# Ternary weight quantiser reworked: in-place rounding on GpSimd, clipping on VectorE, and the order of GpSimd's work

A Trainium2 kernel in raw Bass, reviewed for correctness before it was run.

## The reference

~~~python
import numpy as np
import jax
import jax.numpy as jnp
def _softmax(x, axis=-1):
    return jax.nn.softmax(x, axis=axis)
def _gelu(x):
    return jax.nn.gelu(x, approximate=True)
def _silu(x):
    return jax.nn.silu(x)
def _sigmoid(x):
    return jax.nn.sigmoid(x)
def _layernorm(x, axis=-1, eps=1e-05):
    m = jnp.mean(x, axis=axis, keepdims=True)
    v = jnp.var(x, axis=axis, keepdims=True)
    return (x - m) / jnp.sqrt(v + eps)
def _scatter_add(tgt, idx, src, axis=0):
    return tgt.at[idx].add(src)
def _segment_sum(src, seg, n):
    return jax.ops.segment_sum(src, seg, n)
kernel_name = 'mk_xattn_ffn_d1_seqx_r4_86066b'
def setup_inputs(seed: int=0):
    np.random.seed(seed)
    _w = jnp.asarray
    def _rec_inputs():
        import jax
        import jax.numpy as jnp
        _rk = jax.random.key(seed)
        x = 7.22e-05 + 1 * jax.random.normal(jax.random.fold_in(_rk, 1), (4, 512, 512), jnp.float32)
        _lenS = 512 - jax.random.randint(jax.random.fold_in(_rk, 7), (4,), 0, max(1, 512 // 4) + 1, jnp.int32)
        _lenS2 = 512 - jax.random.randint(jax.random.fold_in(_rk, 8), (4,), 0, max(1, 512 // 4) + 1, jnp.int32)
        _ctx_1024P = jax.random.normal(jax.random.fold_in(_rk, 11), (4, 16, 256), jnp.float32)
        _ctx_1024c = jax.random.dirichlet(jax.random.fold_in(_rk, 511), 0.3 * jnp.ones((16,), jnp.float32), (4, 512))
        _ctx_1024t = jnp.einsum('bsk,bkd->bsd', _ctx_1024c, _ctx_1024P)
        _ctx_1024t = _ctx_1024t * jax.lax.rsqrt(jnp.mean(jnp.square(_ctx_1024t)) + 1e-12) * 0.953939
        ctx_1024 = 2.81802e-05 + 1.00001 * (_ctx_1024t + 0.3 * jax.random.normal(jax.random.fold_in(_rk, 611), (4, 512, 256), jnp.float32))
        return (x, ctx_1024)
    x, ctx_1024 = _rec_inputs()
    def _L0_xattn_setup():
        import jax, jax.numpy as jnp
        import numpy as np
        key = jax.random.key(seed)
        ks = jax.random.split(key, 6)
        B, L, N, C, D = (8, 128, 512, 256, 128)
        return {'teacher_logits': jax.random.normal(ks[0], (B, L, N), dtype=jnp.float32), 'teacher_features': jax.random.normal(ks[1], (B, N, C), dtype=jnp.float32), 'Wq': jax.random.normal(ks[2], (D, C), dtype=jnp.float32) * (1.0 / np.sqrt(C)), 'bq': jnp.zeros((D,), dtype=jnp.float32), 'Wk': jax.random.normal(ks[3], (D, C), dtype=jnp.float32) * (1.0 / np.sqrt(C)), 'bk': jnp.zeros((D,), dtype=jnp.float32)}
    _L0_xattn_all = _L0_xattn_setup()
    _L0_xattn_in = {k: v for k, v in _L0_xattn_all.items() if k in ('Wq', 'bq', 'Wk', 'bk')}
    del _L0_xattn_all
    def _L0_ffn_setup():
        import jax, jax.numpy as jnp
        import numpy as np
        EPS = 1e-08
        def _bit_quant(w):
            scale = jnp.maximum(jnp.mean(jnp.abs(w)), EPS)
            w_ternary = jnp.clip(jnp.round(w / scale), -1.0, 1.0)
            return w + jax.lax.stop_gradient(w_ternary - w)
        key = jax.random.key(seed)
        k = jax.random.split(key, 5)
        emb, dff = (512, 2048)
        B, S = (4, 512)
        x = jax.random.normal(k[0], (B, S, emb), dtype=jnp.float32)
        w1 = jax.random.normal(k[1], (dff, emb), dtype=jnp.float32) * 0.02
        b1 = jax.random.normal(k[2], (dff,), dtype=jnp.float32) * 0.02
        w2 = jax.random.normal(k[3], (emb, dff), dtype=jnp.float32) * 0.02
        b2 = jax.random.normal(k[4], (emb,), dtype=jnp.float32) * 0.02
        return {'x': x, 'w1': w1, 'b1': b1, 'w2': w2, 'b2': b2}
    _L0_ffn_all = _L0_ffn_setup()
    _L0_ffn_in = {k: v for k, v in _L0_ffn_all.items() if k in ('w1', 'b1', 'w2', 'b2')}
    del _L0_ffn_all
    return {'x': x, 'ctx_1024': ctx_1024, 'L0_xattn_Wq': _L0_xattn_in['Wq'], 'L0_xattn_bq': _L0_xattn_in['bq'], 'L0_xattn_Wk': _L0_xattn_in['Wk'], 'L0_xattn_bk': _L0_xattn_in['bk'], 'L0_ffn_w1': _L0_ffn_in['w1'], 'L0_ffn_b1': _L0_ffn_in['b1'], 'L0_ffn_w2': _L0_ffn_in['w2'], 'L0_ffn_b2': _L0_ffn_in['b2']}
def reference(x, ctx_1024, L0_xattn_Wq, L0_xattn_bq, L0_xattn_Wk, L0_xattn_bk, L0_ffn_w1, L0_ffn_b1, L0_ffn_w2, L0_ffn_b2):
    import jax
    import jax.numpy as jnp
    def _L0_xattn_ref(teacher_logits, teacher_features, Wq, bq, Wk, bk):
        import jax, jax.numpy as jnp
        import numpy as np
        query = jnp.einsum('bnc,dc->bnd', teacher_features, Wq) + bq
        key = jnp.einsum('bnc,dc->bnd', teacher_features, Wk) + bk
        energy = jnp.einsum('bnd,bmd->bnm', query, key)
        attention = jax.nn.softmax(energy, axis=-1)
        x_m = jnp.einsum('bln,bmn->blm', teacher_logits, attention)
        return x_m
    def _L0_ffn_ref(x, w1, b1, w2, b2):
        import jax, jax.numpy as jnp
        import numpy as np
        EPS = 1e-08
        def _bit_quant(w):
            scale = jnp.maximum(jnp.mean(jnp.abs(w)), EPS)
            w_ternary = jnp.clip(jnp.round(w / scale), -1.0, 1.0)
            return w + jax.lax.stop_gradient(w_ternary - w)
        w1q = _bit_quant(w1)
        w2q = _bit_quant(w2)
        h = jnp.einsum('bsd,fd->bsf', x, w1q) + b1
        h = jax.nn.gelu(h, approximate=False)
        return jnp.einsum('bsf,df->bsd', h, w2q) + b2
    x = x + _L0_xattn_ref(_layernorm(x, axis=-1), ctx_1024, L0_xattn_Wq, L0_xattn_bq, L0_xattn_Wk, L0_xattn_bk)
    x = x + _L0_ffn_ref(_layernorm(x, axis=-1), L0_ffn_w1, L0_ffn_b1, L0_ffn_w2, L0_ffn_b2)
    return x
_drawn_inputs = setup_inputs
def setup_inputs(seed=0):
    import zlib
    import numpy as np
    out = dict(_drawn_inputs(seed))
    spreads = {'L0_xattn_bq': (0.0, 0.1), 'L0_xattn_bk': (0.0, 2.0)}
    factors = {'L0_ffn_b1': 57.884, 'L0_ffn_b2': 64.0}
    for name, (base, spread) in spreads.items():
        noise = np.random.default_rng([zlib.crc32(name.encode()), seed]).standard_normal(out[name].shape)
        drawn = base * np.exp(spread * noise) if base else spread * noise
        out[name] = jnp.asarray(drawn.astype(out[name].dtype))
    for name, factor in factors.items():
        out[name] = (out[name] * factor).astype(out[name].dtype)
    return out
~~~

## The kernel before

This version passed the check below.

~~~python
from contextlib import ExitStack
import concourse.bass as bass
from concourse import mybir
from concourse.alu_op_type import AluOpType as ALU
ACT = mybir.ActivationFunctionType
AX = mybir.AxisListType
F32 = mybir.dt.float32
F16 = mybir.dt.float16
BF16 = mybir.dt.bfloat16
U8 = mybir.dt.uint8
I32 = mybir.dt.int32
LN_SCALE = 2.0 ** 10
PROB_SCALE = 2.0 ** 15
HIDDEN_TOP = 2.0 ** 14
LN_EPS = 1e-5
QUANT_EPS = 1e-8
def xattn_ffn(nc, x, ctx_in, Wq, bq, Wk, bk, w1, b1, w2, b2, out):
    B, L, D = x.shape
    C = ctx_in.shape[2]
    H = Wq.shape[0]
    F = w1.shape[0]
    P = 128
    NT = L // P
    NC = C // P
    ND = D // P
    NF = F // P
    Q = 4
    R = P // Q
    NCH = 8
    WN = F * D // P
    CH = WN // NCH
    assert ctx_in.shape[1] == L and D == L and H == P and D == ND * P
    with ExitStack() as stack:
        def sb(name, shape, dt=F32):
            return stack.enter_context(nc.sbuf_tensor(name, shape, dt))
        def sem(name):
            return stack.enter_context(nc.semaphore(name))
        x_sb = sb("x_sb", [P, B, NT, D])
        w1_raw = sb("w1_raw", [P, F // R, P])
        w2_raw = sb("w2_raw", [P, D // R, F // Q])
        w1T = sb("w1T", [P, NF, ND, P], F16)
        x2T = sb("x2T", [P, 2, B, ND, L], F16)
        scratch = sb("scratch", [P, 2, NT, D])
        probs = scratch[:, 0]
        xn = scratch[:, 1]
        x2n = sb("x2n", [P, NT, ND, P])
        W_raw = x2n[:, 0:2].rearrange("p a b c -> p a (b c)")[:, :, 0:C]
        ctx_sb = sb("ctx_sb", [P, NT, C])
        ctxT = sb("ctxT", [P, NC, L])
        qkT = sb("qkT", [P, 2, L])
        WT = sb("WT", [P, 2, NC, H])
        xnT = sb("xnT", [P, 2, ND, L], F16)
        probsT = sb("probsT", [P, 2, NT, L], F16)
        is_low = sb("is_low", [P, 2, CH], U8)
        tern = sb("tern", [P, CH], F16)
        abs_out = sb("abs_out", [P, CH], U8)
        x_out = sb("x_out", [P, D], U8)
        b2_sb = sb("b2_sb", [P, D])
        ident = sb("ident", [P, P])
        b1_rows = sb("b1_rows", [NF, P])
        b1_col = sb("b1_col", [P, NF])
        bqk = sb("bqk", [P, 2])
        h_scale = sb("h_scale", [P, NF])
        h_unscale = sb("h_unscale", [P, NF])
        bound = sb("bound", [P, NF])
        abs_sum = sb("abs_sum", [P, 2, NCH])
        abs_row = sb("abs_row", [P, 2])
        abs_all = sb("abs_all", [P, 2])
        cut = sb("cut", [P, 2, 2])
        stats = sb("stats", [P, NT, 6])
        mv = sb("mv", [P, NT, 2])
        var_eps = sb("var_eps", [P, NT])
        neg_mean = sb("neg_mean", [P, NT])
        xsum = sb("xsum", [P, NT])
        xsquare = sb("xsquare", [P, NT])
        rstd = sb("rstd", [P, NT])
        stats2 = sb("stats2", [P, NT, 6])
        mv2 = sb("mv2", [P, NT, 2])
        var_eps2 = sb("var_eps2", [P, NT])
        neg_mean2 = sb("neg_mean2", [P, NT])
        rstd2 = sb("rstd2", [P, NT])
        minus_half = sb("minus_half", [P, NT])
        row_max = sb("row_max", [P, NT])
        row_sum = sb("row_sum", [P, NT])
        row_inv = sb("row_inv", [P, NT])
        w1_flat = w1_raw[:].rearrange("p a b -> p (a b)")
        w2T = w1_flat[:, 0:WN // 2].bitcast(BF16).rearrange("p (k e) -> p k e", k=NF)
        gT_hi = w1_flat[:, WN // 2:WN].bitcast(F16).rearrange("p (k t) -> p k t", k=NF)
        gT_lo = scratch[:].rearrange("p a b c -> p (a b c)").bitcast(F16).rearrange("p (k t) -> p k t", k=NF)
        ps_t = [stack.enter_context(nc.psum_tensor(f"ps_t{i}", [P, L], F32)) for i in range(4)]
        ps_e = [stack.enter_context(nc.psum_tensor(f"ps_e{i}", [P, L], F32)) for i in range(4)]
        W_here, small_in = sem("W_here"), sem("small_in")
        ctx_here = sem("ctx_here")
        x_here = sem("x_here")
        w_here = [[sem(f"w{m + 1}_here{h}") for h in range(2)] for m in range(2)]
        b2_here, out_done = sem("b2_here"), sem("out_done")
        ident_zero, ident_done = sem("ident_zero"), sem("ident_done")
        neg_mean_done = sem("neg_mean_done")
        ln_step, rstd_done, xn_done = sem("ln_step"), sem("rstd_done"), sem("xn_done")
        ln2_step, rstd2_done, x2n_done = sem("ln2_step"), sem("rstd2_done"), sem("x2n_done")
        is_low_done = sem("is_low_done")
        probs_done = sem("probs_done")
        b2_added = sem("b2_added")
        abs_all_done = sem("abs_all_done")
        WT_ready, b1T_ready = sem("WT_ready"), sem("b1T_ready")
        ctxT_ready, qk_ready, scores_ready = sem("ctxT_ready"), sem("qk_ready"), sem("scores_ready")
        xnT_ready, probsT_ready, attn_ready = sem("xnT_ready"), sem("probsT_ready"), sem("attn_ready")
        x2T_ready, hidden_ready, y_ready = sem("x2T_ready"), sem("hidden_ready"), sem("y_ready")
        exp_done, abs_done = sem("exp_done"), sem("abs_done")
        xsum_done, xsquare_done = sem("xsum_done"), sem("xsquare_done")
        probsT_hi_done, xnT_hi_done, x2T_hi_done = sem("probsT_hi_done"), sem("xnT_hi_done"), sem("x2T_hi_done")
        gelu_done, gT_hi_done = sem("gelu_done"), sem("gT_hi_done")
        stats_done, mv_done = sem("stats_done"), sem("mv_done")
        stats2_done, mv2_done = sem("stats2_done"), sem("mv2_done")
        max_done, inv_done, x2_done, y_done = sem("max_done"), sem("inv_done"), sem("x2_done"), sem("y_done")
        abs_row_done, cut_half, cut_done = sem("abs_row_done"), sem("cut_half"), sem("cut_done")
        tern_done, turned_done = sem("tern_done"), sem("turned_done")
        bound_step, h_scale_done, w2T_done = sem("bound_step"), sem("h_scale_done"), sem("w2T_done")
        minus_half_done = sem("minus_half_done")
        bank_read = [sem(f"bank_read{j}") for j in range(4)]
        LAST = B - 1
        def before_step(b, j):
            if b == 0:
                return 1 if j < 2 else 2
            return 4 * b + (0 if j < 2 else 1)
        def n_ctx(b, j):
            return before_step(b, j)
        def n_xn(b, j):
            return before_step(b, j) + (1 if j < 2 and b < LAST else 0)
        def n_qk(b, s):
            return before_step(b, 2 + s) + 1
        def n_probs(b, j):
            return before_step(b, j) + (2 if b < LAST else 1)
        def n_x2(b, j):
            return before_step(b, j) + (3 if b < LAST else 2)
        BY_ACT = 2
        W1_PLAN = [[[], [], [], [], []], [[], [], [0], [], []], [[1], [], [2], [], []], [[3], [4], [5], [6], [7]]]
        def chunk_views(m, c):
            if m == 0:
                src = w1_raw[:].rearrange("p (q k) e -> p q k e", q=Q)[:, :, 2 * c:2 * c + 2]
                dst = w1T[:, 2 * c:2 * c + 2].rearrange("p k j (q r) -> p q (k j) r", q=Q)
            else:
                src = w2_raw[:].rearrange("p e (k c) -> p e k c", c=R)[:, :, 2 * c:2 * c + 2]
                dst = w2T[:, 2 * c:2 * c + 2].rearrange("p k (e r) -> p e k r", r=R)
            return src, dst
        def chunk_shape(m, flat):
            if m == 0:
                return flat.rearrange("p (q k e) -> p q k e", q=Q, k=2)
            return flat.rearrange("p (e k c) -> p e k c", k=2, c=R)
        XN_ORDER = (2, 3, 0, 1)
        AFTER_A = [before_step(LAST, j) + 3 for j in range(4)]
        GROUPS = NF // 4
        def n_hidden(b, g, j):
            first = isinstance(b, int) and b == 0
            return AFTER_A[j] + g if first else AFTER_A[j] + GROUPS * b + 1 + g
        N_X2_LAST = [AFTER_A[j] + GROUPS for j in range(4)]
        x_tiles = x.rearrange("b (t p) d -> b p t d", p=P)
        ctx_tiles = ctx_in.rearrange("b (t p) c -> b p t c", p=P)
        out_tiles = out.rearrange("b (t p) d -> b p t d", p=P)
        w_views = [w1.rearrange("(fb r) (q d) -> q r fb d", r=R, q=Q), w2.rearrange("(eb r) (q f) -> q r eb f", r=R, q=Q)]
        b1_view = b1.rearrange("(q k c) -> k q c", q=Q, k=NF)
        raws = [w1_raw, w2_raw]
        block = stack.enter_context(nc.Block())
        @block.sync
        def _(sp):
            def load_ctx(b):
                if b:
                    sp.wait_ge(ctxT_ready, NC * b)
                sp.dma_start(ctx_sb[:], ctx_tiles[b]).then_inc(ctx_here, 16)
            def load_x(b):
                if b:
                    sp.wait_ge(x_here, 16 * b)
                sp.dma_start(x_sb[:, b], x_tiles[b]).then_inc(x_here, 16)
            def load_w(m, h):
                n = raws[m].shape[1] // 2
                for q in range(Q):
                    sp.dma_start(raws[m][q * R:(q + 1) * R, h * n:(h + 1) * n, :],
                                 w_views[m][q, :, h * n:(h + 1) * n, :]).then_inc(w_here[m][h], 16)
            load_ctx(0)
            sp.dma_start(W_raw[:, 0, :], Wq).then_inc(W_here, 16)
            sp.dma_start(W_raw[:, 1, :], Wk).then_inc(W_here, 16)
            sp.dma_start(b1_rows[:].rearrange("k (q c) -> k q c", q=Q), b1_view).then_inc(small_in, 16)
            load_x(0)
            sp.dma_start(bqk[:, 0:1], bq.rearrange("(p a) -> p a", a=1)).then_inc(small_in, 16)
            sp.dma_start(bqk[:, 1:2], bk.rearrange("(p a) -> p a", a=1)).then_inc(small_in, 16)
            load_w(0, 0)
            load_ctx(1)
            load_x(1)
            load_w(0, 1)
            sp.dma_start(b2_sb[:], b2.rearrange("(a d) -> a d", a=1).to_broadcast([P, D])).then_inc(b2_here, 16)
            load_w(1, 0)
            load_ctx(2)
            load_x(2)
            load_w(1, 1)
            load_ctx(3)
            load_x(3)
            with sp.Fori(0, B) as b:
                for t in range(NT):
                    sp.wait_ge(y_done, NT * b + t + 1)
                    sp.dma_start(out_tiles[b, :, t], x_sb[:, b, t]).then_inc(out_done, 16)
            sp.wait_ge(out_done, 16 * B * NT)
        @block.gpsimd
        def _(pool):
            def inverse_std(b, mv_t, ready, ve, nm, step_done, r, r_done):
                pool.wait_ge(ready, NT * b + NT)
                nc.gpsimd.tensor_scalar(ve[:], mv_t[:, :, 1], LN_EPS, None, ALU.add).then_inc(step_done, 1)
                nc.gpsimd.tensor_scalar(nm[:], mv_t[:, :, 0], -1.0, None, ALU.mult).then_inc(step_done, 1)
                pool.wait_ge(step_done, 2 * b + 2)
                nc.gpsimd.tensor_tensor(r[:], ve[:], minus_half[:], ALU.pow).then_inc(r_done, 1)
                pool.wait_ge(r_done, b + 1)
            def inverse_std_of_sums(b):
                n = b - BY_ACT
                pool.wait_ge(xsum_done, NT * (n + 1))
                nc.gpsimd.tensor_scalar(neg_mean[:], xsum[:], -1.0 / D, 1.0, ALU.mult, ALU.mult).then_inc(neg_mean_done, 1)
                pool.wait_ge(xsquare_done, NT * (n + 1))
                nc.gpsimd.tensor_scalar(var_eps[:], xsquare[:], 1.0 / D, LN_EPS, ALU.mult, ALU.add).then_inc(ln_step, 1)
                pool.wait_ge(ln_step, 2 * BY_ACT + n + 1)
                nc.gpsimd.tensor_tensor(rstd[:], var_eps[:], minus_half[:], ALU.pow).then_inc(rstd_done, 1)
                pool.wait_ge(rstd_done, b + 1)
            def layernorm(b):
                if b < BY_ACT:
                    inverse_std(b, mv, mv_done, var_eps, neg_mean, ln_step, rstd, rstd_done)
                else:
                    inverse_std_of_sums(b)
                if b:
                    pool.wait_ge(xnT_ready, ND * b)
                for t in range(NT):
                    nc.gpsimd.tensor_scalar(xn[:, t], x_sb[:, b, t], neg_mean[:, t:t + 1], rstd[:, t:t + 1],
                                            ALU.add, ALU.mult).then_inc(xn_done, 1)
            def layernorm2(b):
                inverse_std(b, mv2, mv2_done, var_eps2, neg_mean2, ln2_step, rstd2, rstd2_done)
                if b:
                    pool.wait_ge(x2T_ready, ND * b)
                else:
                    pool.wait_ge(WT_ready, 1)
                for t in range(NT):
                    nc.gpsimd.tensor_scalar(x2n[:, t].rearrange("p j (q c) -> p q j c", q=Q),
                                            x_sb[:, b, t].rearrange("p (q j c) -> p q j c", q=Q, j=ND),
                                            neg_mean2[:, t:t + 1], rstd2[:, t:t + 1],
                                            ALU.add, ALU.mult).then_inc(x2n_done, 1)
            def normalise_probs(b):
                for t in range(NT):
                    pool.wait_ge(inv_done, NT * b + t + 1)
                    nc.gpsimd.tensor_scalar(probs[:, t], probs[:, t], row_inv[:, t:t + 1], PROB_SCALE,
                                            ALU.mult, ALU.mult).then_inc(probs_done, 1)
            def add_b2(b):
                if b == 0:
                    pool.wait_ge(b2_here, 16)
                for t in range(NT):
                    pool.wait_ge(x2n_done, NT * b + t + 1)
                    nc.gpsimd.tensor_tensor(x_sb[:, b, t], x_sb[:, b, t], b2_sb[:], ALU.add).then_inc(b2_added, 1)
            def weight_total(m):
                pool.wait_ge(abs_row_done, m + 1)
                nc.gpsimd.partition_all_reduce(abs_all[:, m:m + 1], abs_row[:, m:m + 1], P,
                                               bass.bass_isa.ReduceOp.add).then_inc(abs_all_done, 1)
            def mark_low(m, chunks):
                pool.wait_ge(cut_done, m + 1)
                for c in chunks:
                    n = NCH * m + c
                    if n >= 2:
                        pool.wait_ge(tern_done, n - 1)
                    src, _ = chunk_views(m, c)
                    nc.gpsimd.tensor_scalar(chunk_shape(m, is_low[:, n % 2]), src, cut[:, m, 1:2], None,
                                            ALU.is_lt).then_inc(is_low_done, 1)
            def unscale(c):
                pool.wait_ge(turned_done, NCH + c + 1)
                for k in (2 * c, 2 * c + 1):
                    nc.gpsimd.tensor_scalar(w2T[:, k], w2T[:, k], h_unscale[:, k:k + 1], 1.0,
                                            ALU.mult, ALU.mult).then_inc(w2T_done, 1)
            nc.gpsimd.memset(ident[:], 0.0).then_inc(ident_zero, 1)
            pool.wait_ge(ident_zero, 1)
            nc.gpsimd.affine_select(out=ident[:], in_=ident[:], compare_op=ALU.not_equal, fill=1.0, base=0,
                                    pattern=[[-1, P]], channel_multiplier=1).then_inc(ident_done, 1)
            pool.wait_ge(minus_half_done, 1)
            layernorm(0)
            normalise_probs(0)
            for b in range(B):
                if b < LAST:
                    normalise_probs(b + 1)
                    layernorm(b + 1)
                else:
                    mark_low(0, (5, 6, 7))
                    mark_low(1, (0,))
                layernorm2(b)
                if b == 0 or b == 2:
                    weight_total(b // 2)
                if b < LAST:
                    add_b2(b)
                if b == 0:
                    mark_low(0, (0, 1))
                elif b == 1:
                    mark_low(0, (2,))
                elif b == 2:
                    mark_low(0, (3, 4))
            for c in range(1, NCH):
                mark_low(1, [c])
                if c >= 2:
                    unscale(c - 2)
            unscale(NCH - 2)
            unscale(NCH - 1)
            add_b2(LAST)
        @block.tensor
        def _(pe):
            def turn_ctx(b, n):
                pe.wait_ge(ctx_here, 16 * b + 16)
                for k in range(NC):
                    n(k)
                    for t in range(NT):
                        mm = nc.tensor.transpose(ps_t[k][:, t * P:(t + 1) * P], ctx_sb[:, t, k * P:(k + 1) * P], ident[:])
                    mm.then_inc(ctxT_ready, 1)
            def project(n_ctxT, n):
                for s in range(2):
                    n(s)
                    for k in range(NC):
                        if s == 0:
                            pe.wait_ge(bank_read[k], n_ctxT(k) + 1)
                        mm = nc.tensor.matmul(ps_t[2 + s][:], WT[:, s, k], ctxT[:, k], start=(k == 0), stop=(k == NC - 1))
                    mm.then_inc(qk_ready, 1)
            def scores(n_qkT, free=None):
                for s in range(2):
                    pe.wait_ge(bank_read[2 + s], n_qkT(s) + 1)
                for t in range(NT):
                    if free:
                        free(t)
                    nc.tensor.matmul(ps_e[t][:], qkT[:, 0, t * P:(t + 1) * P], qkT[:, 1], start=True,
                                     stop=True).then_inc(scores_ready, 1)
            def turn_probs(b):
                pe.wait_ge(probs_done, NT * b + NT)
                for j in range(NT):
                    pe.wait_ge(bank_read[j], n_probs(b, j))
                    for t in range(NT):
                        mm = nc.tensor.transpose(ps_t[j][:, t * P:(t + 1) * P], probs[:, t, j * P:(j + 1) * P], ident[:])
                    mm.then_inc(probsT_ready, 1)
            def turn_xn(b):
                pe.wait_ge(xn_done, NT * b + NT)
                for j in XN_ORDER:
                    pe.wait_ge(bank_read[j], n_xn(b, j))
                    for t in range(NT):
                        mm = nc.tensor.transpose(ps_t[j][:, t * P:(t + 1) * P], xn[:, t, j * P:(j + 1) * P], ident[:])
                    mm.then_inc(xnT_ready, 1)
            def turn_x2n(b, n):
                pe.wait_ge(x2n_done, NT * b + NT)
                for j in range(ND):
                    pe.wait_ge(bank_read[j], n(j))
                    for t in range(NT):
                        mm = nc.tensor.transpose(ps_t[j][:, t * P:(t + 1) * P], x2n[:, t, j], ident[:])
                    mm.then_inc(x2T_ready, 1)
            def attend(b, free):
                for t in range(NT):
                    free(t)
                    for n, (u, v) in enumerate(((0, 0), (0, 1), (1, 0))):
                        for j in range(NT):
                            if t == 0 and n == 0:
                                if j == 0:
                                    pe.wait_ge(xnT_hi_done, ND * b + ND)
                                pe.wait_ge(probsT_hi_done, NT * b + j + 1)
                            if t == 0 and n == 1:
                                pe.wait_ge(bank_read[j], n_probs(b, j) + 1)
                            if t == 0 and n == 2:
                                pe.wait_ge(bank_read[j], n_xn(b, j) + 1)
                            mm = nc.tensor.matmul(ps_e[t][:], xnT[:, u, j, t * P:(t + 1) * P], probsT[:, v, j],
                                                  start=(n == 0 and j == 0), stop=(n == 2 and j == NT - 1))
                    mm.then_inc(attn_ready, 1)
            def step(b):
                if b < LAST:
                    turn_ctx(b + 1, lambda k: pe.wait_ge(bank_read[k], n_ctx(b, k)))
                turn_xn(b)
                if b < LAST:
                    project(lambda k: n_ctx(b, k), lambda s: pe.wait_ge(bank_read[2 + s], n_qk(b, s)))
                turn_probs(b)
                def e_bank_taken_to_sbuf(t):
                    if b:
                        pe.wait_ge(x2_done, NT * b - NT + t + 1)
                    else:
                        pe.wait_ge(exp_done, t + 1)
                if b < LAST:
                    scores(lambda s: n_qk(b, s), e_bank_taken_to_sbuf)
                if b > 0:
                    turn_x2n(b - 1, lambda j: n_x2(b, j))
                if b < LAST:
                    attend(b, lambda t: pe.wait_ge(exp_done, NT * b + NT + t + 1))
                else:
                    attend(b, e_bank_taken_to_sbuf)
            def hidden(b, g, first_weights=False):
                for t in range(4):
                    if first_weights and t % 2 == 0:
                        pe.wait_ge(turned_done, 2 * g + t // 2 + 1)
                    pe.wait_ge(bank_read[t], n_hidden(b, g, t))
                    for v in range(2):
                        for j in range(ND):
                            mm = nc.tensor.matmul(ps_t[t][:], w1T[:, g * 4 + t, j], x2T[:, v, b, j],
                                                  start=(v == 0 and j == 0), stop=(v == 1 and j == ND - 1))
                    mm.then_inc(hidden_ready, 1)
            def output(b, free, first_weights=False):
                for t in range(NT):
                    free(t)
                    for k in range(NF):
                        if t == 0 and first_weights:
                            pe.wait_ge(w2T_done, k + 1)
                        if t == 0:
                            pe.wait_ge(bank_read[k % 4], n_hidden(b, k // 4, k % 4) + 1)
                        for part in (gT_hi, gT_lo):
                            mm = nc.tensor.matmul(ps_e[t][:], part[:, k, t * P:(t + 1) * P], w2T[:, k],
                                                  start=(k == 0 and part is gT_hi), stop=(k == NF - 1 and part is gT_lo))
                    mm.then_inc(y_ready, 1)
            pe.wait_ge(ident_done, 1)
            turn_ctx(0, lambda k: None)
            pe.wait_ge(W_here, 16 * 2)
            for s in range(2):
                for k in range(NC):
                    mm = nc.tensor.transpose(ps_t[2][:, (2 * s + k) * P:(2 * s + k + 1) * P],
                                             W_raw[:, s, k * P:(k + 1) * P], ident[:])
            mm.then_inc(WT_ready, 1)
            pe.wait_ge(small_in, 16 * 3)
            nc.tensor.transpose(ps_t[3][:, 0:NF], b1_rows[:], ident[0:NF, 0:NF]).then_inc(b1T_ready, 1)
            project(lambda k: 0, lambda s: pe.wait_ge(bank_read[2 + s], 1))
            scores(lambda s: 1)
            for b in range(B):
                step(b)
            with pe.Fori(0, GROUPS) as g:
                hidden(0, g, first_weights=True)
            output(0, lambda t: pe.wait_ge(x2_done, NT * LAST + t + 1), first_weights=True)
            turn_x2n(LAST, lambda j: N_X2_LAST[j])
            with pe.Fori(1, B) as b:
                with pe.Fori(0, GROUPS) as g:
                    hidden(b, g)
                output(b, lambda t: pe.wait_ge(y_done, NT * b - NT + t + 1))
        @block.scalar
        def _(act):
            def copy_ctxT(b):
                for k in range(NC):
                    act.wait_ge(ctxT_ready, NC * b + k + 1)
                    nc.scalar.copy(ctxT[:, k], ps_t[k][:]).then_inc(bank_read[k], 1)
            def copy_qk(b):
                for s in range(2):
                    act.wait_ge(qk_ready, 2 * b + s + 1)
                    nc.scalar.activation(qkT[:, s], ps_t[2 + s][:], ACT.Identity,
                                         bias=bqk[:, s:s + 1]).then_inc(bank_read[2 + s], 1)
            def exps(b):
                for t in range(NT):
                    act.wait_ge(max_done, NT * b + t + 1)
                    nc.scalar.activation(probs[:, t], ps_e[t][:], ACT.Exp, bias=row_max[:, t:t + 1],
                                         accum_out=row_sum[:, t:t + 1]).then_inc(exp_done, 1)
            def high_probs(b):
                for n, j in enumerate(range(NT)):
                    act.wait_ge(probsT_ready, NT * b + n + 1)
                    nc.scalar.copy(probsT[:, 0, j], ps_t[j][:]).then_inc(probsT_hi_done, 1)
            def high_ln(ready, b, order, dst, done):
                for n, j in enumerate(order):
                    act.wait_ge(ready, ND * b + n + 1)
                    nc.scalar.mul(dst(j), ps_t[j][:], LN_SCALE).then_inc(done, 1)
            def sum_x(b):
                act.wait_ge(x_here, 16 * b + 16)
                if b > BY_ACT:
                    act.wait_ge(xsquare_done, NT * (b - BY_ACT))
                for t in range(NT):
                    if t:
                        act.wait_ge(xsum_done, NT * (b - BY_ACT) + t)
                    nc.scalar.activation(x_out[:], x_sb[:, b, t], ACT.Identity,
                                         accum_out=xsum[:, t:t + 1]).then_inc(xsum_done, 1)
            def sum_squares(b):
                act.wait_ge(neg_mean_done, b - BY_ACT + 1)
                for t in range(NT):
                    if t:
                        act.wait_ge(xsquare_done, NT * (b - BY_ACT) + t)
                    nc.scalar.activation(x_out[:], x_sb[:, b, t], ACT.Square, bias=neg_mean[:, t:t + 1],
                                         accum_out=xsquare[:, t:t + 1]).then_inc(xsquare_done, 1)
            def sum_abs(m, chunks=range(NCH)):
                flat = raws[m][:].rearrange("p a b -> p (a b)")
                for c in chunks:
                    if c % (NCH // 2) == 0:
                        act.wait_ge(w_here[m][c // (NCH // 2)], 16 * Q)
                    if m or c:
                        act.wait_ge(abs_done, NCH * m + c)
                    nc.scalar.activation(abs_out[:], flat[:, c * CH:(c + 1) * CH], ACT.Abs,
                                         accum_out=abs_sum[:, m, c:c + 1]).then_inc(abs_done, 1)
            def step(b):
                if b < LAST:
                    copy_ctxT(b + 1)
                high_ln(xnT_ready, b, XN_ORDER, lambda j: xnT[:, 0, j], xnT_hi_done)
                if BY_ACT <= b + 1 < B:
                    sum_x(b + 1)
                if b < LAST:
                    copy_qk(b + 1)
                high_probs(b)
                if b < LAST:
                    exps(b + 1)
                if b > 0:
                    high_ln(x2T_ready, b - 1, range(ND), lambda j: x2T[:, 0, b - 1, j], x2T_hi_done)
                if BY_ACT <= b + 1 < B:
                    sum_squares(b + 1)
                if b == 0:
                    sum_abs(0)
                elif b < LAST:
                    sum_abs(1, range((b - 1) * NCH // 2, b * NCH // 2))
            def gelus(b, g):
                for pair in range(2):
                    for t in (2 * pair, 2 * pair + 1):
                        act.wait_ge(hidden_ready, NF * b + 4 * g + t + 1)
                        nc.scalar.activation(ps_t[t][:], ps_t[t][:], ACT.Gelu, scale=1.0 / LN_SCALE,
                                             bias=b1_col[:, bass.ds(4 * g + t, 1)]).then_inc(gelu_done, 1)
                    for t in (2 * pair, 2 * pair + 1):
                        act.wait_ge(gelu_done, NF * b + 4 * g + t + 1)
                        nc.scalar.activation(gT_hi[:, 4 * g + t], ps_t[t][:], ACT.Identity,
                                             scale=h_scale[:, bass.ds(4 * g + t, 1)]).then_inc(gT_hi_done, 1)
            copy_ctxT(0)
            act.wait_ge(WT_ready, 1)
            nc.scalar.copy(WT[:].rearrange("p s k h -> p (s k h)"), ps_t[2][:]).then_inc(bank_read[2], 1)
            act.wait_ge(small_in, 16 * 3)
            copy_qk(0)
            exps(0)
            for b in range(B):
                step(b)
            act.wait_ge(turned_done, NCH)
            act.wait_ge(h_scale_done, 1)
            gelus(0, 0)
            with act.Fori(1, GROUPS) as g:
                gelus(0, g)
            high_ln(x2T_ready, LAST, range(ND), lambda j: x2T[:, 0, LAST, j], x2T_hi_done)
            with act.Fori(1, B) as b:
                with act.Fori(0, GROUPS) as g:
                    gelus(b, g)
        @block.vector
        def _(dve):
            def low_probs(b):
                for n, j in enumerate(range(NT)):
                    dve.wait_ge(probsT_hi_done, NT * b + n + 1)
                    nc.vector.tensor_tensor(probsT[:, 1, j], ps_t[j][:], probsT[:, 0, j],
                                            ALU.subtract).then_inc(bank_read[j], 1)
            def low_ln(hi_done, b, order, hi, lo):
                for n, j in enumerate(order):
                    dve.wait_ge(hi_done, ND * b + n + 1)
                    nc.vector.scalar_tensor_tensor(out=lo(j), in0=ps_t[j][:], scalar=LN_SCALE, in1=hi(j),
                                                   op0=ALU.mult, op1=ALU.subtract).then_inc(bank_read[j], 1)
            def inverse(b, t):
                dve.wait_ge(exp_done, NT * b + t + 1)
                nc.vector.reciprocal(row_inv[:, t:t + 1], row_sum[:, t:t + 1]).then_inc(inv_done, 1)
            def maxima(b):
                for t in range(NT):
                    dve.wait_ge(scores_ready, NT * b + t + 1)
                    nc.vector.tensor_reduce(row_max[:, t:t + 1], ps_e[t][:], AX.X, ALU.max,
                                            negate=True).then_inc(max_done, 1)
                    if t >= 2:
                        inverse(b, t - 2)
            def moments(b):
                dve.wait_ge(x_here, 16 * b + 16)
                for t in range(NT):
                    nc.vector.bn_stats(stats[:, t], x_sb[:, b, t]).then_inc(stats_done, 1)
                for t in range(NT):
                    dve.wait_ge(stats_done, NT * b + t + 1)
                    nc.vector.bn_aggr(mv[:, t], stats[:, t]).then_inc(mv_done, 1)
            def moments2(b, t):
                dve.wait_ge(x2_done, NT * b + t + 1)
                nc.vector.bn_stats(stats2[:, t], x_sb[:, b, t]).then_inc(stats2_done, 1)
            def residual(b, t):
                dve.wait_ge(attn_ready, NT * b + t + 1)
                nc.vector.scalar_tensor_tensor(out=x_sb[:, b, t], in0=ps_e[t][:], scalar=1.0 / (LN_SCALE * PROB_SCALE),
                                               in1=x_sb[:, b, t], op0=ALU.mult, op1=ALU.add).then_inc(x2_done, 1)
            def aggregate2(b):
                for t in range(NT):
                    dve.wait_ge(stats2_done, NT * b + t + 1)
                    nc.vector.bn_aggr(mv2[:, t], stats2[:, t]).then_inc(mv2_done, 1)
            def abs_rows(m):
                dve.wait_ge(abs_done, NCH * (m + 1))
                nc.vector.tensor_reduce(abs_row[:, m:m + 1], abs_sum[:, m], AX.X, ALU.add).then_inc(abs_row_done, 1)
            def quantiser_cut(m):
                dve.wait_ge(abs_all_done, m + 1)
                nc.vector.tensor_scalar(cut[:, m, 0:1], abs_all[:, m:m + 1], 0.5 / (F * D), 0.5 * QUANT_EPS,
                                        ALU.mult, ALU.max).then_inc(cut_half, 1)
                dve.wait_ge(cut_half, m + 1)
                nc.vector.tensor_scalar(cut[:, m, 1:2], cut[:, m, 0:1], -1.0, None, ALU.mult).then_inc(cut_done, 1)
            def quantise(m, c):
                n = NCH * m + c
                src, dst = chunk_views(m, c)
                t_out = tern[:] if m == 0 else tern[:].bitcast(BF16)
                dve.wait_ge(is_low_done, n + 1)
                if n:
                    dve.wait_ge(turned_done, n)
                nc.vector.scalar_tensor_tensor(out=chunk_shape(m, t_out), in0=src, scalar=cut[:, m, 0:1],
                                               in1=chunk_shape(m, is_low[:, n % 2]),
                                               op0=ALU.is_gt, op1=ALU.subtract).then_inc(tern_done, 1)
                dve.wait_ge(tern_done, n + 1)
                if m == 0:
                    flat = t_out.rearrange("p (q n r) -> p q n r", q=Q, r=R)
                else:
                    flat = t_out.rearrange("p (e k c) -> p e k c", k=2, c=R)
                nc.vector.transpose(dst, flat).then_inc(turned_done, 1)
            def step(b):
                low_ln(xnT_hi_done, b, XN_ORDER, lambda j: xnT[:, 0, j], lambda j: xnT[:, 1, j])
                for c in W1_PLAN[b][0]:
                    quantise(0, c)
                low_probs(b)
                if b == 1:
                    quantiser_cut(0)
                if b == LAST:
                    quantiser_cut(1)
                if b < LAST:
                    maxima(b + 1)
                if b > 0:
                    low_ln(x2T_hi_done, b - 1, range(ND), lambda j: x2T[:, 0, b - 1, j],
                           lambda j: x2T[:, 1, b - 1, j])
                if b < LAST:
                    inverse(b + 1, NT - 2)
                    inverse(b + 1, NT - 1)
                    if b + 1 < BY_ACT:
                        moments(b + 1)
                for t in range(NT):
                    for c in W1_PLAN[b][1 + t]:
                        quantise(0, c)
                    residual(b, t)
                    if t:
                        moments2(b, t - 1)
                moments2(b, NT - 1)
                aggregate2(b)
                if b == 0:
                    abs_rows(0)
                if b == LAST - 1:
                    abs_rows(1)
            def low_gelus(b, g, tiles=range(4)):
                for t in tiles:
                    dve.wait_ge(gT_hi_done, NF * b + 4 * g + t + 1)
                    nc.vector.scalar_tensor_tensor(out=gT_lo[:, 4 * g + t], in0=ps_t[t][:],
                                                   scalar=h_scale[:, bass.ds(4 * g + t, 1)], in1=gT_hi[:, 4 * g + t],
                                                   op0=ALU.mult, op1=ALU.subtract).then_inc(bank_read[t], 1)
            def results(b):
                for t in range(NT):
                    dve.wait_ge(y_ready, NT * b + t + 1)
                    dve.wait_ge(b2_added, NT * b + t + 1)
                    nc.vector.tensor_tensor(x_sb[:, b, t], ps_e[t][:], x_sb[:, b, t], ALU.add).then_inc(y_done, 1)
            nc.vector.memset(minus_half[:], -0.5).then_inc(minus_half_done, 1)
            moments(0)
            dve.wait_ge(b1T_ready, 1)
            nc.vector.tensor_copy(b1_col[:], ps_t[3][:, 0:NF]).then_inc(bank_read[3], 1)
            dve.wait_ge(bank_read[3], 1)
            nc.vector.tensor_scalar(bound[:].bitcast(I32), b1_col[:].bitcast(I32), 0x7FFFFFFF, None,
                                    ALU.bitwise_and).then_inc(bound_step, 1)
            dve.wait_ge(bound_step, 1)
            nc.vector.tensor_scalar(bound[:], bound[:], float(D + 1), None, ALU.add).then_inc(bound_step, 1)
            dve.wait_ge(bound_step, 2)
            nc.vector.tensor_scalar(bound[:].bitcast(I32), bound[:].bitcast(I32), 0x7F800000, None,
                                    ALU.bitwise_and).then_inc(bound_step, 1)
            dve.wait_ge(bound_step, 3)
            nc.vector.tensor_scalar(h_unscale[:], bound[:], 1.0 / HIDDEN_TOP, None, ALU.mult).then_inc(bound_step, 1)
            dve.wait_ge(bound_step, 4)
            nc.vector.reciprocal(h_scale[:], h_unscale[:]).then_inc(h_scale_done, 1)
            maxima(0)
            inverse(0, NT - 2)
            inverse(0, NT - 1)
            for b in range(B):
                step(b)
            for g in range(GROUPS):
                for half in range(2):
                    low_gelus(0, g, (2 * half, 2 * half + 1))
                    quantise(1, 2 * g + half)
            results(0)
            low_ln(x2T_hi_done, LAST, range(ND), lambda j: x2T[:, 0, LAST, j], lambda j: x2T[:, 1, LAST, j])
            with dve.Fori(1, B) as b:
                with dve.Fori(0, GROUPS) as g:
                    low_gelus(b, g)
                results(b)
_INS = ["x", "ctx_1024", "L0_xattn_Wq", "L0_xattn_bq", "L0_xattn_Wk", "L0_xattn_bk",
        "L0_ffn_w1", "L0_ffn_b1", "L0_ffn_w2", "L0_ffn_b2"]
def kernel(**inputs):
    import numpy as np
    import concourse.bacc as bacc
    from concourse.bass_utils import run_bass_kernel_spmd
    nc = bacc.Bacc("TRN2", target_bir_lowering=False, num_devices=1)
    arrays, args = {}, []
    for name in _INS:
        a = np.ascontiguousarray(inputs[name])
        arrays[f"in_{name}"] = a
        args.append(nc.dram_tensor(f"in_{name}", a.shape, mybir.dt.from_np(a.dtype), kind="ExternalInput").ap())
    shape = arrays["in_x"].shape
    out = nc.dram_tensor("out", shape, F32, kind="ExternalOutput").ap()
    xattn_ffn(nc, *args, out)
    r = run_bass_kernel_spmd(nc, [arrays], core_ids=[0])
    return r.results[0]["out"]
~~~

## The change

The quantiser now follows the reference's form: scale the weight, round it, clip it to ±1. GpSimd multiplies each raw chunk by the reciprocal of the mean absolute weight and adds 1.5·2^23, so the fp32 result is rounded to an integer in place. VectorE subtracts the constant, clips in two tensor_scalar instructions through a 16-bit buffer, and transposes as before. The mark buffer disappears, so GpSimd no longer waits for `tern_done` between chunks and can round the w1 chunks earlier, ahead of the b2 additions.

~~~diff
--- before.py
+++ after.py
@@ -13,8 +13,9 @@
 PROB_SCALE = 2.0 ** 15
 HIDDEN_TOP = 2.0 ** 14
 LN_EPS = 1e-5
 QUANT_EPS = 1e-8
+ROUND = 1.5 * 2.0 ** 23
 def xattn_ffn(nc, x, ctx_in, Wq, bq, Wk, bk, w1, b1, w2, b2, out):
     B, L, D = x.shape
     C = ctx_in.shape[2]
     H = Wq.shape[0]
@@ -50,9 +51,9 @@
         qkT = sb("qkT", [P, 2, L])
         WT = sb("WT", [P, 2, NC, H])
         xnT = sb("xnT", [P, 2, ND, L], F16)
         probsT = sb("probsT", [P, 2, NT, L], F16)
-        is_low = sb("is_low", [P, 2, CH], U8)
+        whole = sb("whole", [P, CH], F16)
         tern = sb("tern", [P, CH], F16)
         abs_out = sb("abs_out", [P, CH], U8)
         x_out = sb("x_out", [P, D], U8)
         b2_sb = sb("b2_sb", [P, D])
@@ -65,9 +66,10 @@
         bound = sb("bound", [P, NF])
         abs_sum = sb("abs_sum", [P, 2, NCH])
         abs_row = sb("abs_row", [P, 2])
         abs_all = sb("abs_all", [P, 2])
-        cut = sb("cut", [P, 2, 2])
+        scale = sb("scale", [P, 2])
+        inv_scale = sb("inv_scale", [P, 2])
         stats = sb("stats", [P, NT, 6])
         mv = sb("mv", [P, NT, 2])
         var_eps = sb("var_eps", [P, NT])
         neg_mean = sb("neg_mean", [P, NT])
@@ -97,9 +99,9 @@
         ident_zero, ident_done = sem("ident_zero"), sem("ident_done")
         neg_mean_done = sem("neg_mean_done")
         ln_step, rstd_done, xn_done = sem("ln_step"), sem("rstd_done"), sem("xn_done")
         ln2_step, rstd2_done, x2n_done = sem("ln2_step"), sem("rstd2_done"), sem("x2n_done")
-        is_low_done = sem("is_low_done")
+        rounded = sem("rounded")
         probs_done = sem("probs_done")
         b2_added = sem("b2_added")
         abs_all_done = sem("abs_all_done")
         WT_ready, b1T_ready = sem("WT_ready"), sem("b1T_ready")
@@ -112,10 +114,10 @@
         gelu_done, gT_hi_done = sem("gelu_done"), sem("gT_hi_done")
         stats_done, mv_done = sem("stats_done"), sem("mv_done")
         stats2_done, mv2_done = sem("stats2_done"), sem("mv2_done")
         max_done, inv_done, x2_done, y_done = sem("max_done"), sem("inv_done"), sem("x2_done"), sem("y_done")
-        abs_row_done, cut_half, cut_done = sem("abs_row_done"), sem("cut_half"), sem("cut_done")
-        tern_done, turned_done = sem("tern_done"), sem("turned_done")
+        abs_row_done, scale_done, inv_scale_done = sem("abs_row_done"), sem("scale_done"), sem("inv_scale_done")
+        whole_done, tern_done, turned_done = sem("whole_done"), sem("tern_done"), sem("turned_done")
         bound_step, h_scale_done, w2T_done = sem("bound_step"), sem("h_scale_done"), sem("w2T_done")
         minus_half_done = sem("minus_half_done")
         bank_read = [sem(f"bank_read{j}") for j in range(4)]
         LAST = B - 1
@@ -252,17 +254,14 @@
             def weight_total(m):
                 pool.wait_ge(abs_row_done, m + 1)
                 nc.gpsimd.partition_all_reduce(abs_all[:, m:m + 1], abs_row[:, m:m + 1], P,
                                                bass.bass_isa.ReduceOp.add).then_inc(abs_all_done, 1)
-            def mark_low(m, chunks):
-                pool.wait_ge(cut_done, m + 1)
+            def round_weights(m, chunks):
+                pool.wait_ge(inv_scale_done, m + 1)
                 for c in chunks:
-                    n = NCH * m + c
-                    if n >= 2:
-                        pool.wait_ge(tern_done, n - 1)
                     src, _ = chunk_views(m, c)
-                    nc.gpsimd.tensor_scalar(chunk_shape(m, is_low[:, n % 2]), src, cut[:, m, 1:2], None,
-                                            ALU.is_lt).then_inc(is_low_done, 1)
+                    nc.gpsimd.tensor_scalar(src, src, inv_scale[:, m:m + 1], ROUND, ALU.mult,
+                                            ALU.add).then_inc(rounded, 1)
             def unscale(c):
                 pool.wait_ge(turned_done, NCH + c + 1)
                 for k in (2 * c, 2 * c + 1):
                     nc.gpsimd.tensor_scalar(w2T[:, k], w2T[:, k], h_unscale[:, k:k + 1], 1.0,
@@ -277,24 +276,21 @@
             for b in range(B):
                 if b < LAST:
                     normalise_probs(b + 1)
                     layernorm(b + 1)
-                else:
-                    mark_low(0, (5, 6, 7))
-                    mark_low(1, (0,))
                 layernorm2(b)
                 if b == 0 or b == 2:
                     weight_total(b // 2)
+                if b == 0:
+                    round_weights(0, (0, 1))
+                elif b == 1:
+                    round_weights(0, (2, 3, 4))
+                elif b == 2:
+                    round_weights(0, (5, 6, 7))
                 if b < LAST:
                     add_b2(b)
-                if b == 0:
-                    mark_low(0, (0, 1))
-                elif b == 1:
-                    mark_low(0, (2,))
-                elif b == 2:
-                    mark_low(0, (3, 4))
-            for c in range(1, NCH):
-                mark_low(1, [c])
+            for c in range(NCH):
+                round_weights(1, [c])
                 if c >= 2:
                     unscale(c - 2)
             unscale(NCH - 2)
             unscale(NCH - 1)
@@ -562,24 +558,27 @@
                     nc.vector.bn_aggr(mv2[:, t], stats2[:, t]).then_inc(mv2_done, 1)
             def abs_rows(m):
                 dve.wait_ge(abs_done, NCH * (m + 1))
                 nc.vector.tensor_reduce(abs_row[:, m:m + 1], abs_sum[:, m], AX.X, ALU.add).then_inc(abs_row_done, 1)
-            def quantiser_cut(m):
+            def quantiser_scale(m):
                 dve.wait_ge(abs_all_done, m + 1)
-                nc.vector.tensor_scalar(cut[:, m, 0:1], abs_all[:, m:m + 1], 0.5 / (F * D), 0.5 * QUANT_EPS,
-                                        ALU.mult, ALU.max).then_inc(cut_half, 1)
-                dve.wait_ge(cut_half, m + 1)
-                nc.vector.tensor_scalar(cut[:, m, 1:2], cut[:, m, 0:1], -1.0, None, ALU.mult).then_inc(cut_done, 1)
+                nc.vector.tensor_scalar(scale[:, m:m + 1], abs_all[:, m:m + 1], 1.0 / (F * D), QUANT_EPS,
+                                        ALU.mult, ALU.max).then_inc(scale_done, 1)
+                dve.wait_ge(scale_done, m + 1)
+                nc.vector.reciprocal(inv_scale[:, m:m + 1], scale[:, m:m + 1]).then_inc(inv_scale_done, 1)
             def quantise(m, c):
                 n = NCH * m + c
                 src, dst = chunk_views(m, c)
-                t_out = tern[:] if m == 0 else tern[:].bitcast(BF16)
-                dve.wait_ge(is_low_done, n + 1)
+                w_out, t_out = (whole[:], tern[:]) if m == 0 else (whole[:].bitcast(BF16), tern[:].bitcast(BF16))
+                dve.wait_ge(rounded, n + 1)
+                if n:
+                    dve.wait_ge(tern_done, n)
+                nc.vector.tensor_scalar(chunk_shape(m, w_out), src, ROUND, 1.0, ALU.subtract,
+                                        ALU.min).then_inc(whole_done, 1)
+                dve.wait_ge(whole_done, n + 1)
                 if n:
                     dve.wait_ge(turned_done, n)
-                nc.vector.scalar_tensor_tensor(out=chunk_shape(m, t_out), in0=src, scalar=cut[:, m, 0:1],
-                                               in1=chunk_shape(m, is_low[:, n % 2]),
-                                               op0=ALU.is_gt, op1=ALU.subtract).then_inc(tern_done, 1)
+                nc.vector.tensor_scalar(t_out, w_out, -1.0, None, ALU.max).then_inc(tern_done, 1)
                 dve.wait_ge(tern_done, n + 1)
                 if m == 0:
                     flat = t_out.rearrange("p (q n r) -> p q n r", q=Q, r=R)
                 else:
@@ -590,11 +589,11 @@
                 for c in W1_PLAN[b][0]:
                     quantise(0, c)
                 low_probs(b)
                 if b == 1:
-                    quantiser_cut(0)
+                    quantiser_scale(0)
                 if b == LAST:
-                    quantiser_cut(1)
+                    quantiser_scale(1)
                 if b < LAST:
                     maxima(b + 1)
                 if b > 0:
                     low_ln(x2T_hi_done, b - 1, range(ND), lambda j: x2T[:, 0, b - 1, j],
~~~

## The check

The check is the build for the chip, then a run in the instruction-level simulator with its race detector on. The run must end, and the outputs must be finite and agree with the reference within bounds. The ways it can end:

A. it passes
B. a data race: two accesses to the same memory (SBUF, PSUM or DRAM) that nothing orders, a PSUM bank conflict among them
C. a semaphore race: a wait that different increments can meet, or an increment or clear that is not ordered with a wait and can change what the wait sees
D. deadlock or hang: instructions wait on each other for ever, whether the build finds the cycle, the simulator stops, or the run times out
E. NaN or inf turns up in an output or on the way
F. wrong values: finite, but they differ from the reference by more than the check allows
G. a read of memory that was never written or still holds another tile's data, or an access out of bounds
H. the build refuses the kernel: no space, an operand or instruction that the hardware rules do not allow, or a check of the builder such as low-precision accumulation
I. the chip stops the program with an error

## The review, before the run

**In-place writes to `w1_raw` and `w2_raw` (highest risk).** These buffers were read-only after loading; GpSimd now writes them.
- ScalarE's `sum_abs` must finish first. The chain is `abs_done` ≥ 8(m+1), `abs_row_done`, `abs_all_done`, `scale_done`, `inv_scale_done`, then `pool.wait_ge(inv_scale_done, m + 1)`. It also covers the load DMAs, because ScalarE waited on `w_here`.
- VectorE reads chunk n after `dve.wait_ge(rounded, n + 1)`. GpSimd increments `rounded` once per chunk, w1 0..7 then w2 0..7, and `quantise` runs in that order.
- GpSimd may write chunk c+1 while VectorE reads chunk c. For w1, chunk c covers elements 2048q+256c to +255 in each partition. For w2 it covers 512e+64c to +63. Chunks interleave but share no byte. Only a detector that used bounding ranges would object.

**Aliases of `w1_raw`.** `w2T` and `gT_hi` live in it.
- VectorE writes `w2T` only after waiting for `rounded` ≥ 8 and finishing its own w1 reads.
- ScalarE writes `gT_hi` after `act.wait_ge(turned_done, NCH)`, which follows chunk 7's `whole_done` and `tern_done` waits.

**`whole` and `tern`.**
- `whole` is rewritten after `tern_done` ≥ n, so the previous clip has read it.
- `tern` is rewritten after `turned_done` ≥ n, so the previous transpose has read it.
- The reads wait on `whole_done` and `tern_done` ≥ n+1. The Trainium skill's VectorE page warns that same-engine read-after-write needs a semaphore; each step here has one.

**Deadlock, by GpSimd trip.**
- b=0: it stops for `inv_scale_done` ≥ 1, which VectorE gives in step 1 after `low_probs(1)`. That needs `normalise_probs(1)` and `layernorm(1)`, both already issued. `add_b2(0)` now comes later, but only `results` waits on `b2_added`.
- b=1: chunks 2–4 bring `rounded` to 5. VectorE step 2 needs at most 3, and the start of step 3 needs 4.
- b=2: `weight_total(1)` needs the end of VectorE step 2, which needs only `rounded` ≥ 3. Chunks 5–7 then bring 8, before `layernorm2(3)` waits for the end of VectorE step 3.
- Tail: w2 chunk c is rounded before `unscale(c - 2)` waits for `turned_done` ≥ 7+c. At c=2 that is 9, and VectorE needs only `rounded` ≥ 9 for it; 11 have been issued.

**Lost ordering.** The removed `tern_done` wait protected only `is_low`, which is gone. `x2n`, `x_sb` and `neg_mean2` keep their `x2T_ready`, `mv2_done` and `x2n_done` waits. `inv_scale` columns are separate per m.

**Numerics.** 12582912 is exact in fp32 and the spacing there is 1. The stored sum is therefore the nearest integer with ties to even, as in `jnp.round`, whether or not the intermediate is rounded. Values near ±7 stay in that binade. Subtracting the constant is exact, and small integers fit fp16 and bf16. Min 1 followed by max −1 is the clip.

Multiplying by a reciprocal can differ from division by about an ulp. Over roughly a million weights per matrix, that gives a few hundredths of an expected flip. One w1 flip moves outputs by about 1 against a spread of several hundred.

**Shapes and operands.** `chunk_shape` gives [128,4,2,128] and [128,16,2,32], matching `src`. Pointer plus immediate on GpSimd already occurs in `normalise_probs`. No old name (`is_low`, `cut`, `mark_low`) remains.

**Space.** `whole` takes 2048 bytes per partition, the same as `is_low`. `scale` plus `inv_scale` replace 16 bytes with 16. The total is about 212,300 bytes. The Trainium skill's SBUF page gives about 208 KiB usable, so it is tight but at most one 32-byte pad larger. Semaphores rise by one, to about 65.

**PSUM and uninitialised reads.** No bank use changes, and every new buffer is written before it is read.

**Least trusted place:** `nc.gpsimd.tensor_scalar(src, src, inv_scale[:, m:m + 1], ROUND, ...)`, which writes interleaved chunk views beside VectorE's reads.

Chances: A 88%, B 5%, C 1%, D 1%, E 0.5%, F 2%, G 0.5%, H 1.5%, I 0.5%.
Forecast: A.

## The result

The version passed the check.

## Why

The run shows only that the check passed. The reasons below come from reading the code, and every variant named is not run.

**The new in-place write.** `nc.gpsimd.tensor_scalar(src, src, inv_scale[:, m:m + 1], ROUND, ALU.mult,` overwrites weights that ScalarE has read for the absolute sum.
- The write is held by `pool.wait_ge(inv_scale_done, m + 1)`. That value follows `scale_done`, `abs_all_done` and `abs_row_done`, and `abs_rows` starts only at `dve.wait_ge(abs_done, NCH * (m + 1))`. All eight chunk sums are therefore done.
- A wait of plain `m` would let w1 rounding read `inv_scale` before VectorE has written it; the sums would still be covered, because `weight_total(0)` has already waited for `abs_row_done` ≥ 1.

**VectorE reads what GpSimd wrote.** `rounded` rises once per chunk, in the order w1 0..7 then w2 0..7. `dve.wait_ge(rounded, n + 1)` uses the same numbering.
- GpSimd may run ahead, because chunks share no element. In w1, chunk c holds 256c to 256c+255 of each 2048. In w2 it holds 64c to 64c+63 of each 512.
- Waiting for `n` would let VectorE read a chunk that is still being rounded.

**Memory reused by `w2T` and `gT_hi`.** Both lie in `w1_raw`.
- VectorE writes `w2T` only after passing `rounded` ≥ 8 and turning all of w1.
- ScalarE writes `gT_hi` only after `act.wait_ge(turned_done, NCH)`, which stands behind the same waits.

**Two 16-bit buffers.** `whole` is refilled after `tern_done` ≥ n and `tern` after `turned_done` ≥ n. Each read waits for its own write at n+1, although all these instructions are on VectorE. Leaving out `dve.wait_ge(whole_done, n + 1)` would leave a read after a write on one engine unordered.

**GpSimd order.** In VectorE's code, `quantise(0, 5)` in step 3 stands before `aggregate2(3)`. In GpSimd's code, `round_weights(0, (5, 6, 7))` stands in trip b=2, before `layernorm2(3)` in trip b=3.
- `layernorm2(3)` waits for `mv2_done` 16, which the end of VectorE's step 3 gives. That step needs `rounded` 8, already supplied.
- If the three chunks came after `layernorm2(3)`, GpSimd would wait for VectorE and VectorE for GpSimd.
- Moving `add_b2` later is harmless, since only `results` waits on `b2_added`.

**Numerics.** 1.5·2^23 keeps both signs in a binade with spacing 1, so the sum is an integer with ties to even. With 2^23, negative weights would fall where the spacing is 0.5 and could come out as half-integers. VectorE subtracts first and then takes the minimum with 1. The reverse order would clip the large biased number.

**Not settled.** The result gives no error size, so it does not show whether any weight near a tie flipped against the reference. It covers the inputs of that run only.

## On a chip

The pass leaves open whether the chip's reciprocal, and the multiply and add on GpSimd, give the same last bits as the simulator; a weight next to a tie could then round the other way. The Trainium skill's GPSIMD page says that its ordinary elementwise path computes in fp32, but nothing shown compares these bits with silicon.

## The review in hindsight

The review forecast A and was right. Two steps decided it. It noticed that the raw weight buffers "were read-only after loading; GpSimd now writes them", and traced the wait back to the absolute sums. It also walked the GpSimd trips and found that chunks 5–7 "bring 8, before `layernorm2(3)`".

Its least trusted place, the interleaved chunk views, it had already answered by giving the element ranges, apart from a detector that used bounding ranges; the run reported no race. Its doubt about space, with roughly 500 bytes left by its own total, is closed by the build.

One thin spot lies in the numerics. The flip estimate covers only reciprocal against division. The mean is also summed in another order than the reference's, and an error in it shifts every threshold together. The version before used the same sums and passed, so this was not a new exposure, but the estimate should have said so.

## What to carry to other kernels

When a buffer that was only read becomes one that is rewritten in place, list every earlier reader and every later reader or alias, and follow the semaphore chain between each and the new write. When work moves within an in-order engine's program, recount what each other engine's step needs before the moved work's next wait. Outside TensorE, put a semaphore between dependent instructions of one engine too, as each step of `quantise` does. For rounding by a large constant, check the fp32 spacing on both sides of zero.
